# A change to a kernel

A Trainium2 kernel in raw Bass. Each change is traced through the code before it is run; then its result is given, and at the end why.

## The inputs

From the reference program:

~~~python
kernel_name = 'mk_xattn_seq_d1_seqx_r4_ac4c1b'
_drawn_inputs = setup_inputs
def setup_inputs(seed: int=0):
    np.random.seed(seed)
    _w = jnp.asarray
    def _rec_inputs():
        import jax
        import jax.numpy as jnp
        _rk = jax.random.key(seed)
        x = -0.0002928 + 1 * jax.random.normal(jax.random.fold_in(_rk, 1), (8, 256, 256), jnp.float32)
        _lenS = 256 - jax.random.randint(jax.random.fold_in(_rk, 7), (8,), 0, max(1, 256 // 4) + 1, jnp.int32)
        _lenS2 = 256 - jax.random.randint(jax.random.fold_in(_rk, 8), (8,), 0, max(1, 256 // 4) + 1, jnp.int32)
        _ctx_768P = jax.random.normal(jax.random.fold_in(_rk, 11), (8, 16, 192), jnp.float32)
        _ctx_768c = jax.random.dirichlet(jax.random.fold_in(_rk, 511), 0.3 * jnp.ones((16,), jnp.float32), (8, 256))
        _ctx_768t = jnp.einsum('bsk,bkd->bsd', _ctx_768c, _ctx_768P)
        _ctx_768t = _ctx_768t * jax.lax.rsqrt(jnp.mean(jnp.square(_ctx_768t)) + 1e-12) * 0.953939
        ctx_768 = 2.09791e-05 + 1.00001 * (_ctx_768t + 0.3 * jax.random.normal(jax.random.fold_in(_rk, 611), (8, 256, 192), jnp.float32))
        return (x, ctx_768)
    x, ctx_768 = _rec_inputs()
    def _L0_xattn_setup():
        import jax, jax.numpy as jnp
        import numpy as np
        D_Q, D_CTX, N_HEADS, HEAD_DIM = (256, 192, 16, 64)
        INNER = N_HEADS * HEAD_DIM
        EPS = 1e-05
        def _layernorm(x, gamma, beta):
            mu = jnp.mean(x, axis=-1, keepdims=True)
            var = jnp.var(x, axis=-1, keepdims=True)
            return (x - mu) * jax.lax.rsqrt(var + EPS) * gamma + beta
        key = jax.random.key(seed)
        ks = jax.random.split(key, 8)
        B, NQ, NC = (4, 256, 256)
        s_q = 1.0 / np.sqrt(D_Q)
        s_c = 1.0 / np.sqrt(D_CTX)
        s_i = 1.0 / np.sqrt(INNER)
        return {'x': jax.random.normal(ks[0], (B, NQ, D_Q), jnp.float32), 'context': jax.random.normal(ks[1], (B, NC, D_CTX), jnp.float32), 'Wq': jax.random.normal(ks[2], (D_Q, INNER), jnp.float32) * s_q, 'Wk': jax.random.normal(ks[3], (D_CTX, INNER), jnp.float32) * s_c, 'Wv': jax.random.normal(ks[4], (D_CTX, INNER), jnp.float32) * s_c, 'Wo': jax.random.normal(ks[5], (INNER, D_Q), jnp.float32) * s_i, 'bo': jnp.zeros((D_Q,), jnp.float32), 'gamma': jnp.ones((D_Q,), jnp.float32), 'beta': jnp.zeros((D_Q,), jnp.float32)}
    _L0_xattn_all = _L0_xattn_setup()
    _L0_xattn_in = {k: v for k, v in _L0_xattn_all.items() if k in ('Wq', 'Wk', 'Wv', 'Wo', 'bo', 'gamma', 'beta')}
    del _L0_xattn_all
    return {'x': x, 'ctx_768': ctx_768, 'L0_xattn_Wq': _L0_xattn_in['Wq'], 'L0_xattn_Wk': _L0_xattn_in['Wk'], 'L0_xattn_Wv': _L0_xattn_in['Wv'], 'L0_xattn_Wo': _L0_xattn_in['Wo'], 'L0_xattn_bo': _L0_xattn_in['bo'], 'L0_xattn_gamma': _L0_xattn_in['gamma'], 'L0_xattn_beta': _L0_xattn_in['beta']}
def setup_inputs(seed=0):
    import zlib
    import numpy as np
    out = dict(_drawn_inputs(seed))
    spreads = {'L0_xattn_bo': (0.0, 0.1), 'L0_xattn_gamma': (1.0, 0.2), 'L0_xattn_beta': (0.0, 0.309)}
    factors = {}
    for name, (base, spread) in spreads.items():
        noise = np.random.default_rng([zlib.crc32(name.encode()), seed]).standard_normal(out[name].shape)
        drawn = base * np.exp(spread * noise) if base else spread * noise
        out[name] = jnp.asarray(drawn.astype(out[name].dtype))
    for name, factor in factors.items():
        out[name] = (out[name] * factor).astype(out[name].dtype)
    return out
~~~

## The kernel

This version passes the check below. Parts that the changes do not touch are left out, as marked.

~~~python
import concourse.bass as bass
from concourse import mybir
from contextlib import ExitStack
import itertools
def cross_attention_block(nc, x, ctx_in, w_q, w_k, w_v, w_o, b_o, gamma, beta, out):
    fp32 = mybir.dt.float32
    fp32r = mybir.dt.float32r
    ALU = mybir.AluOpType
    ACT = mybir.ActivationFunctionType
    AX = mybir.AxisListType.X
    P = 128
    SEQS, ROWS, D = x.shape
    D_CTX = ctx_in.shape[2]
    INNER = w_q.shape[1]
    HEAD = 64
    HALF = P // 2
    PAIRS = INNER // P
    RT = ROWS // P
    DT = D // P
    EPS = 1e-5
    SCALE = HEAD ** -0.5
    GROUP = 4
    BATCH = 2
    HEADS = 2 * BATCH
    PER_SEQ = PAIRS // BATCH
    STEPS = SEQS * PER_SEQ
    LAST = STEPS + 2
    CT = 3
    CREST = D_CTX - P
# ... lines 30 to 33 left out
    QUART, PIECE = INNER // 4, INNER // 2
    QK_TILES = (K0, K0 + 1, Q0, Q0 + 1)
    def quarter(n):
        return [(i, n * QUART, (n + 1) * QUART) for i in QK_TILES]
    PIECES = quarter(0) + quarter(1) + [(i, 0, PIECE) for i in (V0, V0 + 1)]
# ... lines 39 to 41 left out
    FOR_K = {0: 2, 2: 6, 4: 12, 6: 17}
    FOR_Q = {0: 4, 2: 8, 4: 14, 6: 19}
    FOR_V = {0: 10, 1: 22}
    FOR_O = {0: 15, 1: 20, 2: 23, 3: 24}
    LO_VECTOR = (0, 4, 5, 9, 13, 19, 20, 21)
    LO_POOL = (1, 2, 3, 6, 7, 8, 10, 11, 12, 14, 15, 16, 17, 18, 22, 23)
    WARM = 6
    X_BUFS = 3
    SHIFT = 16
    V_HALF = GROUP * P // 2
    with ExitStack() as ctx:
        def sb(name, shape, dt=fp32):
            return ctx.enter_context(nc.sbuf_tensor(name, shape, dt))
        def bank(name):
            return ctx.enter_context(nc.psum_tensor(name, [P, 512], fp32))
        def sem(name):
            return ctx.enter_context(nc.semaphore(name))
# ... lines 59 to 66 left out
        ident = sb("ident", [P, P])
# ... lines 68 to 85 left out
        x_norm = sb("x_norm", [P, RT, D])
        x_bias = sb("x_bias", [P, 2, RT, D])
        h_full = sb("h_full", [P, DT, ROWS])
        prob = sb("prob", [P, HEADS, RT, ROWS])
# ... lines 90 to 97 left out
        rstd = sb("rstd", [P, RT])
        neg_max = sb("neg_max", [P, HEADS, RT])
        sums = sb("sums", [P, HEADS, RT])
        inv = sb("inv", [P, HEADS, RT])
        ring = [(bank(f"ring{2 * k}_ps"), bank(f"ring{2 * k + 1}_ps")) for k in range(3)]
        mix_ps = bank("mix_ps")
        o_ps = bank("o_ps")
        def qk_banks(u):
            return ring[u % 3 if u else 2]
        def score_bank(u, e):
            return ring[(u - e // 2) % 3][e % 2]
        def context_bank(b):
            return {0: ring[1][0], 1: o_ps}.get(b, mix_ps)
        x_banks = ring[0]
        def part(high, i, c0, c1):
            if i < V0:
                return (w_lo, w_hi)[high][:, i, c0:c1]
            if i < O0:
                return (wv_lo, wv_hi)[high][:, i - V0, c0:c1]
            return (wo_lo, wo_hi)[high][:, i - O0, c0:c1]
        def turned_half(e):
            pair = prob_t[:, e // 2 * 2:e // 2 * 2 + 2, :, :]
            return pair.rearrange("p h j (r x i) -> p (h j r) x i", x=2, i=HALF)[:, :, e % 2, :]
        w_in = [sem(f"w_in{i}") for i in range(len(PIECES))]
        x_loaded = [sem(f"x_loaded{k}") for k in range(X_BUFS)]
        c_loaded = [sem("c_loaded0"), sem("c_loaded1")]
        small_in = sem("small_in")
        bo_in = sem("bo_in")
        ident_zero = sem("ident_zero")
        consts_ready = sem("consts_ready")
        w_hi_ready = sem("w_hi_ready")
        w_lo_ready = sem("w_lo_ready")
        w_lo_pool_ready = sem("w_lo_pool_ready")
        stats_done = sem("stats_done")
        aggr_done = sem("aggr_done")
        var_ready = sem("var_ready")
        rstd_ready = sem("rstd_ready")
        x_norm_first = sem("x_norm_first")
        x_norm_ready = sem("x_norm_ready")
        x_bias_ready = sem("x_bias_ready")
        x_turned = sem("x_turned")
        c_turned = sem("c_turned")
        h_full_ready = sem("h_full_ready")
        h_hi_first = sem("h_hi_first")
        h_second = sem("h_second")
        h_hi_ready = sem("h_hi_ready")
        h_lo_ready = sem("h_lo_ready")
        c_hi_ready = sem("c_hi_ready")
        c_lo_ready = sem("c_lo_ready")
        c_rest_ready = sem("c_rest_ready")
        c_val_ready = sem("c_val_ready")
        projected = sem("projected")
        qk_hi_ready = sem("qk_hi_ready")
        qk_lo_ready = sem("qk_lo_ready")
        v_made = sem("v_made")
        v_ready = sem("v_ready")
        scores_made = sem("scores_made")
        max_ready = sem("max_ready")
        prob_ready = sem("prob_ready")
        inv_ready = sem("inv_ready")
        scaled_pool = sem("scaled_pool")
        scaled_vector = sem("scaled_vector")
        turned = sem("turned")
        prob_t_ready = [sem("prob_t_ready_even"), sem("prob_t_ready_odd")]
        mixed = sem("mixed")
        mix_hi_ready = sem("mix_hi_ready")
        mix_lo_ready = sem("mix_lo_ready")
        o_added = sem("o_added")
        y_part = sem("y_part")
        y_ready = sem("y_ready")
        y_free = [sem("y_free0"), sem("y_free1")]
        block = ctx.enter_context(nc.Block())
        def of_seq(u, offset, first=0):
            b, rest = divmod(u - offset, PER_SEQ)
            return b if rest == 0 and first <= b < SEQS else None
        def before(n, pieces):
            return sum(1 for piece in pieces if piece < n)
        def high_ready(engine, n):
            engine.wait_ge(w_hi_ready, n)
        def low_ready(engine, n):
            engine.wait_ge(w_lo_ready, before(n, LO_VECTOR))
            engine.wait_ge(w_lo_pool_ready, before(n, LO_POOL))
        LOAD, STATS, TURN_C, TURN_X, SPLIT_H, PUT = -5, -5, -4, -3, -2, PER_SEQ + 1
        @block.sync
        def _(sp):
            def load_weight(n):
                i, c0, c1 = PIECES[n]
                dst = w_raw[:, i, c0:c1]
                if i in (Q0, Q0 + 1):
                    sp.dma_start(dst, w_q[(i - Q0) * P:(i - Q0 + 1) * P, c0:c1])\
                        .then_inc(w_in[n], 16)
                elif i < O0:
                    w = w_k if i < Q0 else w_v
                    if i in (K0, V0):
                        sp.dma_start(dst, w[0:P, c0:c1]).then_inc(w_in[n], 16)
                    else:
                        for half in range(2):
                            sp.dma_start(w_raw[half * HALF:(half + 1) * HALF, i, c0:c1],
                                         w[P:D_CTX, c0:c1]).then_inc(w_in[n], 16)
                else:
                    first = ((i - O0) * GROUP + c0 // D) * P
                    rows = w_o[first:first + (c1 - c0) // D * P, :]
                    sp.dma_start(dst.rearrange("p (g n) -> p g n", n=D),
                                 rows.rearrange("(g p) n -> p g n", p=P)).then_inc(w_in[n], 16)
            def load_x(b):
                sp.dma_start(x_in[:, b % X_BUFS, :, :], x_v[b]).then_inc(x_loaded[b % X_BUFS], 16)
            def load_c(b):
                sp.dma_start(c_in[:, b % 2, :, :], c_v[b]).then_inc(c_loaded[b % 2], 16)
            load_x(0)
            for n in range(0, 10):
                load_weight(n)
            load_x(1)
            load_c(1)
            for n in range(10, len(PIECES)):
                load_weight(n)
            sp.dma_start(bo_b[:, :], b_o.partition_broadcast(P)).then_inc(bo_in, 16)
            def step(u):
                b = of_seq(u, LOAD, 2)
                if b is not None:
                    if b >= X_BUFS:
                        sp.wait_ge(x_norm_ready, b - X_BUFS + 1)
                        sp.wait_ge(x_bias_ready, b - X_BUFS + 1)
                    load_x(b)
                    sp.wait_ge(c_turned, b - 1)
                    load_c(b)
                b = of_seq(u, PUT)
                if u == LAST - 1:
                    sp.wait_ge(y_ready, SEQS)
                    sp.dma_start(y_v[SEQS - 1, :, 0, :], y_sb[:, b % 2, 0, :])\
                        .then_inc(y_free[b % 2], 16)
                elif b is not None:
                    sp.wait_ge(y_ready, b + 1)
                    sp.dma_start(y_v[b], y_sb[:, b % 2, :, :]).then_inc(y_free[b % 2], 16)
            for u in range(-1, LAST):
                step(u)
            sp.wait_ge(y_free[0], 16 * (SEQS // 2 + 1))
            sp.wait_ge(y_free[1], 16 * (SEQS // 2 + 2))
        @block.gpsimd
        def _(pool):
            pool.dma_start(gamma_c[:, :], gamma.rearrange("(t p) -> p t", p=P),
                           allow_slow_non_contiguous=True).then_inc(small_in, 16)
            pool.dma_start(beta_c[:, :], beta.rearrange("(t p) -> p t", p=P),
                           allow_slow_non_contiguous=True).then_inc(small_in, 16)
            nc.gpsimd.memset(ident[:, :], 0.0).then_inc(ident_zero, 1)
            nc.gpsimd.memset(neg_half[:, :], -0.5).then_inc(ident_zero, 1)
            pool.wait_ge(ident_zero, 2)
            nc.gpsimd.affine_select(out=ident[:, :], in_=ident[:, :], compare_op=ALU.not_equal,
                                    fill=1.0, base=0, pattern=[[-1, P]], channel_multiplier=1)\
                .then_inc(consts_ready, 1)
            def weight_lo(n):
                i, c0, c1 = PIECES[n]
                pool.wait_ge(w_hi_ready, n + 1)
                nc.gpsimd.tensor_tensor(part(False, i, c0, c1), w_raw[:, i, c0:c1],
                                        part(True, i, c0, c1).bitcast(fp32), ALU.subtract)\
                    .then_inc(w_lo_pool_ready, 1)
            def deviation(b):
                pool.wait_ge(var_ready, b + 1)
                nc.gpsimd.tensor_tensor(rstd[:, :], var_eps[:, :], neg_half[:, :], ALU.pow)\
                    .then_inc(rstd_ready, 1)
            def norm(b):
                pool.wait_ge(x_turned, b)
                pool.wait_ge(rstd_ready, b + 1)
                for r in range(RT):
                    last = nc.gpsimd.tensor_scalar(x_norm[:, r, :], x_in[:, b % X_BUFS, r, :],
                                                   mean_var[:, r, 0:1], rstd[:, r:r + 1],
                                                   ALU.subtract, ALU.mult)
                last.then_inc(x_norm_ready, 1)
            def context_for_values(b):
                if b >= 3:
                    pool.wait_ge(v_made, PER_SEQ * (b - 1))
                pool.wait_ge(c_lo_ready, b + 1)
                for k in range(CT):
                    last = nc.gpsimd.tensor_copy(c_val[:, b % 2, k, :], c_t[:, b % 2, k, :])
                last.then_inc(c_val_ready, 1)
            def bias(b):
                for r in range(RT):
                    last = nc.gpsimd.tensor_tensor(x_bias[:, b % 2, r, :], x_in[:, b % X_BUFS, r, :],
                                                   bo_b[:, :], ALU.add)
                last.then_inc(x_bias_ready, 1)
            deviation(0)
            for n in (1, 2, 3, 6, 7):
                weight_lo(n)
            weight_lo(8)
            def hidden_lo(b):
                pool.wait_ge(h_hi_ready, DT * b)
                for d in range(DT):
                    nc.gpsimd.tensor_tensor(h_lo[:, b % 2, d, :], h_full[:, d, :],
                                            h_hi[:, b % 2, d, :].bitcast(fp32),
                                            ALU.subtract).then_inc(h_lo_ready, 1)
            def step(u):
                if u == 1:
                    weight_lo(14)
                b = 1 if u == 1 else of_seq(u, TURN_C, 2)
                if b is not None:
                    deviation(b)
                    if b >= 2:
# ... lines 294 to 296 left out
                if 0 <= u < STEPS:
                    for e in range(HEADS - 1):
                        pool.wait_ge(inv_ready, HEADS * u + e + 1)
                        for r in range(RT):
                            last = nc.gpsimd.tensor_scalar(prob[:, e, r, :], prob[:, e, r, :],
# ... lines 302 to 304 left out
                if u == 1:
                    pool.wait_ge(scaled_vector, u + 1)
                for n in {0: (10, 11, 12), 1: (15, 16, 17, 18)}.get(u, ()):
                    weight_lo(n)
# ... lines 309 to 316 left out
                for b in (0, 1) if u == PER_SEQ else (of_seq(u, SPLIT_H, 2),):
                    if b is not None:
                        if b == 0:
                            pool.wait_ge(bo_in, 16)
                        if b >= 2:
                            pool.wait_ge(y_ready, b - 1)
                        pool.wait_ge(x_norm_ready, b + 1)
                        bias(b)
            for u in range(-1, LAST):
                step(u)
        @block.scalar
        def _(act):
            act.dma_start(c_in[:, 0, :, :], c_v[0]).then_inc(c_loaded[0], 16)
            def weight_hi(n):
                i, c0, c1 = PIECES[n]
                act.wait_ge(w_in[n], 32 if i in (K0 + 1, V0 + 1) else 16)
                nc.scalar.activation(part(True, i, c0, c1), w_raw[:, i, c0:c1], ACT.Copy)\
                    .then_inc(w_hi_ready, 1)
            def context_hi(b, ps):
                nc.scalar.activation(c_t[:, b % 2, 0, :], ps[:, 0:ROWS], ACT.Copy)
                nc.scalar.activation(c_t[HALF:P, b % 2, 1, :], ps[HALF:P, ROWS:2 * ROWS], ACT.Copy)\
                    .then_inc(c_hi_ready, 1)
            def context_again(b):
                act.wait_ge(c_hi_ready, b + 1)
                nc.scalar.activation(c_rest[:, b % 2, :], c_t[HALF:P, b % 2, 1, :], ACT.Copy)\
                    .then_inc(c_rest_ready, 1)
            def hidden(b, ps):
                for d in range(DT):
                    last = nc.scalar.activation(h_full[:, d, :], ps[:, d * ROWS:(d + 1) * ROWS],
                                                ACT.Identity, bias=beta_c[:, d:d + 1],
                                                scale=gamma_c[:, d:d + 1])
                    last.then_inc(h_full_ready, 1)
            weight_hi(0)
            act.wait_ge(c_turned, 1)
            context_hi(0, context_bank(0))
            for n in (1, 2, 3):
                weight_hi(n)
            act.wait_ge(small_in, 32)
            act.wait_ge(x_turned, 1)
            nc.scalar.activation(h_hi[:, 0, 0, :], x_banks[0][:, 0:ROWS], ACT.Identity,
                                 bias=beta_c[:, 0:1], scale=gamma_c[:, 0:1])\
# ... lines 358 to 363 left out
            def step(u):
                def values_out(n, ps):
                    act.wait_ge(v_made, n + 1)
                    nc.scalar.activation(v_sb[:, n // RT % 2, n % RT, :], ps[:, :], ACT.Copy)\
                        .then_inc(v_ready, 1)
                if u == 1:
                    weight_hi(14)
                def probabilities(e):
                    if 0 <= u < STEPS:
                        act.wait_ge(max_ready, HEADS * u + e + 1)
                        for r in range(RT):
                            last = nc.scalar.activation(prob[:, e, r, :],
                                                        score_bank(u, e)[:, r * ROWS:(r + 1) * ROWS],
                                                        ACT.Exp, bias=neg_max[:, e, r:r + 1],
                                                        accum_out=sums[:, e, r:r + 1])
                        last.then_inc(prob_ready, 1)
                def keys_hi(a):
                    t = BATCH * u + BATCH + a
                    if t < BATCH * STEPS:
                        act.wait_ge(projected, t + 1)
                        nc.scalar.activation(qk_hi[:, a, :, 0:ROWS],
                                             qk_banks(u + 1)[a][:, :].rearrange("p (a b) -> p a b", b=ROWS),
                                             ACT.Copy)\
                            .then_inc(qk_hi_ready, 1)
                probabilities(0)
                probabilities(1)
                if u == 1:
                    act.wait_ge(c_turned, 2)
                    context_hi(1, context_bank(1))
                if u == 2:
                    weight_hi(19)
                if u == STEPS:
                    for a in range(BATCH):
                        act.wait_ge(mixed, u + a)
                        nc.scalar.activation(mix_hi[:, a, :], (mix_ps, ring[2][0])[a][:, 0:ROWS],
                                             ACT.Copy).then_inc(mix_hi_ready, 1)
                elif 1 <= u < STEPS - 1:
                    act.wait_ge(mixed, u)
                    nc.scalar.activation(mix_hi[:, :, :].rearrange("p a b -> p (a b)"),
                                         mix_ps[:, :], ACT.Copy).then_inc(mix_hi_ready, 1)
                probabilities(2)
                keys_hi(0)
                if u == -1:
                    weight_hi(6)
                    weight_hi(7)
                if u == 2:
                    weight_hi(20)
                    weight_hi(21)
                if u >= 2:
                    keys_hi(1)
                probabilities(3)
                if u < 2:
                    keys_hi(1)
                if u == -1:
                    weight_hi(8)
                    weight_hi(9)
                    context_again(0)
                if u == 0:
                    values_out(0, mix_ps)
                    weight_hi(10)
                    weight_hi(11)
                    values_out(1, o_ps)
                if u == 1:
                    weight_hi(15)
                    weight_hi(16)
                def prepared():
                    b = of_seq(u, TURN_C, 2)
                    if b is not None:
                        act.wait_ge(c_turned, b + 1)
                        context_hi(b, context_bank(b))
                    b = of_seq(u, TURN_X, 1)
                    if b is not None:
                        act.wait_ge(h_lo_ready, DT * b)
                        act.wait_ge(x_turned, b + 1)
                        hidden(b, mix_ps)
                    if u == 2:
                        values_out(2, mix_ps)
                    if 2 <= u < STEPS - 1:
                        act.wait_ge(v_made, u + 2)
                        for k, ps in enumerate(qk_banks(u + 1)):
                            last = nc.scalar.activation(
                                v_sb[:, (u + 1) // RT % 2, (u + 1) % RT,
                                     k * V_HALF:(k + 1) * V_HALF],
                                ps[:, 0:V_HALF], ACT.Copy)
                        last.then_inc(v_ready, 1)
                if u != 1:
                    prepared()
                if 0 <= u < STEPS:
                    if u >= 1:
                        act.wait_ge(mixed, u)
                    for e in range(0, HEADS, 2):
                        act.wait_ge(turned, HEADS * u + e + 1)
                        nc.scalar.activation(turned_half(e), score_bank(u, e)[:, :]
                                             .rearrange("p (k i) -> p k i", i=HALF), ACT.Copy)\
                            .then_inc(prob_t_ready[0], 1)
                if u == 0:
                    weight_hi(12)
                    weight_hi(13)
                if u == 1:
                    prepared()
                    weight_hi(17)
                    weight_hi(18)
                if u == 2:
                    context_again(1)
                    weight_hi(22)
                if u == 3:
                    weight_hi(23)
                b = of_seq(u, TURN_C, 2)
                if b is not None:
                    context_again(b)
            for u in range(-1, LAST):
                step(u)
            act.wait_ge(y_ready, SEQS + 1)
            act.dma_start(y_v[SEQS - 1, :, 1, :], y_sb[:, 1, 1, :]).then_inc(y_free[1], 16)
        @block.vector
        def _(dve):
            for k in range(2):
                nc.vector.memset(y_sb[:, k, :, :], 0.0).then_inc(y_free[k], 16)
            def weight_lo(n):
                i, c0, c1 = PIECES[n]
                dve.wait_ge(w_hi_ready, n + 1)
                nc.vector.tensor_tensor(part(False, i, c0, c1), w_raw[:, i, c0:c1],
                                        part(True, i, c0, c1).bitcast(fp32), ALU.subtract)\
                    .then_inc(w_lo_ready, 1)
            def rows_statistics(b, r):
                k = b % X_BUFS
                dve.wait_ge(x_loaded[k], 16 * (b // X_BUFS + 1))
                nc.vector.bn_stats(bn[:, r, :], x_in[:, k, r, :]).then_inc(stats_done, 1)
            def variance(b):
                dve.wait_ge(stats_done, RT * (b + 1))
                nc.vector.memset(var_eps[:, :], 0.0)
                for r in range(RT):
                    last = nc.vector.bn_aggr(mean_var[:, r, :], bn[:, r, :])
                last.then_inc(aggr_done, 1)
            def deviation_base(b):
                dve.wait_ge(aggr_done, b + 1)
                nc.vector.tensor_scalar(var_eps[:, :], mean_var[:, :, 1], EPS, None, ALU.add)\
                    .then_inc(var_ready, 1)
            def statistics(b):
                for r in range(RT):
                    rows_statistics(b, r)
                variance(b)
                deviation_base(b)
            def norm(b, rows=range(RT)):
                dve.wait_ge(rstd_ready, b + 1)
                for r in rows:
                    last = nc.vector.tensor_scalar(x_norm[:, r, :], x_in[:, b, r, :],
                                                   mean_var[:, r, 0:1], rstd[:, r:r + 1],
                                                   ALU.subtract, ALU.mult)
                    if r == RT - 1:
                        last.then_inc(x_norm_ready, 1)
                    elif b == 0:
                        last.then_inc(x_norm_first, 1)
            def context_lo_wide(b, ps):
                nc.vector.tensor_tensor(c_t[:, b % 2, 2, :], ps[:, 0:ROWS],
                                        c_t[:, b % 2, 0, :].bitcast(fp32), ALU.subtract)
            def context_lo_narrow(b, ps):
                dve.wait_ge(c_hi_ready, b + 1)
                nc.vector.tensor_tensor(c_t[0:HALF, b % 2, 1, :], ps[HALF:P, ROWS:2 * ROWS],
                                        c_t[HALF:P, b % 2, 1, :].bitcast(fp32), ALU.subtract)\
                    .then_inc(c_lo_ready, 1)
            def context_lo(b, ps):
                dve.wait_ge(c_hi_ready, b + 1)
                context_lo_wide(b, ps)
                context_lo_narrow(b, ps)
# ... lines 529 to 534 left out
            dve.wait_ge(small_in, 32)
            dve.wait_ge(x_turned, 1)
            nc.vector.tensor_scalar(h_full[:, 1, :], x_banks[1][:, 0:ROWS], gamma_c[:, 1:2],
                                    beta_c[:, 1:2], ALU.mult, ALU.add).then_inc(h_second, 1)
# ... lines 539 to 544 left out
            nc.vector.tensor_tensor(h_lo[:, 0, 0, :], h_full[:, 0, :],
                                    h_hi[:, 0, 0, :].bitcast(fp32), ALU.subtract)\
                .then_inc(h_lo_ready, DT)
            def step(u):
                if u == STEPS:
# ... lines 550 to 562 left out
                def maximum(e):
                    if 0 <= u < STEPS:
                        dve.wait_ge(scores_made, HEADS * u + e + 1)
                        nc.vector.tensor_reduce(neg_max[:, e, :],
                                                score_bank(u, e)[:, :].rearrange("p (r j) -> p r j", r=RT),
                                                AX, ALU.max, negate=True).then_inc(max_ready, 1)
                def inverse(e):
                    if 0 <= u < STEPS:
                        dve.wait_ge(prob_ready, HEADS * u + e + 1)
                        nc.vector.reciprocal(inv[:, e, :], sums[:, e, :]).then_inc(inv_ready, 1)
                def last_head():
                    inverse(HEADS - 1)
                    if 0 <= u < STEPS:
                        dve.wait_ge(inv_ready, HEADS * u + HEADS)
                        for r in range(RT):
                            last = nc.vector.tensor_scalar(prob[:, HEADS - 1, r, :],
                                                           prob[:, HEADS - 1, r, :],
                                                           inv[:, HEADS - 1, r:r + 1], SCALE,
                                                           ALU.mult, ALU.mult)
                        last.then_inc(scaled_vector, 1)
                def keys_lo(a):
                    t = BATCH * u + BATCH + a
                    if t < BATCH * STEPS:
                        dve.wait_ge(qk_hi_ready, t + 1)
                        nc.vector.tensor_tensor(qk_lo[:, a, :, 0:ROWS],
                                                qk_banks(u + 1)[a][:, :]
                                                .rearrange("p (a b) -> p a b", b=ROWS),
                                                qk_hi[:, a, :, 0:ROWS].bitcast(fp32),
                                                ALU.subtract)\
                            .then_inc(qk_lo_ready, 1)
# ... lines 593 to 626 left out
                elif u == STEPS - 1:
                    dve.wait_ge(mixed, u)
                    nc.vector.tensor_copy(mix_hi[:, :, :].rearrange("p a b -> p (a b)"),
                                          mix_ps[:, :]).then_inc(mix_hi_ready, 1)
                    inverse(2)
                if 1 <= u < STEPS:
# ... lines 633 to 644 left out
                if u == 1:
                    dve.wait_ge(x_turned, 1)
                    norm(1, (0,))
                keys_lo(0)
# ... lines 649 to 669 left out
                if b is not None:
                    for d in range(DT):
                        dve.wait_ge(h_full_ready, DT * b + d)
                        nc.vector.tensor_copy(h_hi[:, b % 2, d, :], h_full[:, d, :])\
                            .then_inc(h_hi_ready, 1)
# ... lines 675 to 677 left out
                if 0 <= u < STEPS:
                    if u >= 1:
                        dve.wait_ge(mixed, u)
                    for e in range(1, HEADS, 2):
                        dve.wait_ge(turned, HEADS * u + e + 1)
                        nc.vector.tensor_copy(turned_half(e), score_bank(u, e)[:, :]
                                              .rearrange("p (k i) -> p k i", i=HALF))\
# ... lines 685 to 690 left out
        def _(pe):
            def context_products(high, low):
                tiles = ((0, 0), (1, 1), (0, 2))
                return [(high, i, k) for i, k in tiles] + [(low, i, k) for i, k in tiles[:2]]
            def keep_warm(times):
                for _ in range(times):
                    nc.tensor.transpose(o_ps[:, 0:P], ident[:, :], ident[:, :])
            def turn_c(b, ps):
                for d, first in enumerate((0, D_CTX - P)):
                    for r in range(RT):
                        last = nc.tensor.transpose(
                            ps[:, d * ROWS + r * P:d * ROWS + (r + 1) * P],
                            c_in[:, b % 2, r, first:first + P], ident[:, :])
                last.then_inc(c_turned, 1)
            def turn_x(banks, apart):
                for d in range(DT):
                    for r in range(RT):
                        last = nc.tensor.transpose(
                            banks[d][:, d * apart + r * P:d * apart + (r + 1) * P],
                            x_norm[:, r, d * P:(d + 1) * P], ident[:, :])
                last.then_inc(x_turned, 1)
            def scores(u):
                if u >= 3:
                    pe.wait_ge(v_ready, u + 1)
                for a in range(BATCH):
# ... lines 716 to 719 left out
                    if u == 0 and a == 1:
                        for k in range(BATCH):
                            keys(BATCH + k, k, parts=(1,))
                    pe.wait_ge(qk_lo_ready, BATCH * u + (a + 1 if u == 0 else BATCH))
                    if u >= 1 and a == 1:
                        for h in range(2):
# ... lines 726 to 737 left out
            def mix(w):
# ... lines 739 to 745 left out
                if b is not None:
                    pe.wait_ge(h_full_ready, DT * b + 1)
                for a in range(BATCH):
                    for h in range(2):
# ... lines 750 to 796 left out
            def queries(t, a):
# ... lines 798 to 805 left out
                elif p == 0:
                    pe.wait_ge(h_lo_ready, DT * b + DT)
                for n, (w, h) in enumerate(((w_hi, h_hi), (w_lo, h_hi), (w_hi, h_lo))):
                    if n == 1 and t in FOR_Q:
                        low_ready(pe, FOR_Q[t])
                    if n == 2 and t == 0:
                        pe.wait_ge(h_lo_ready, DT)
                    for d in range(DT):
                        last = nc.tensor.matmul(ps[:, ROWS:2 * ROWS],
# ... lines 815 to 818 left out
            def output(w):
# ... lines 820 to 827 left out
                if w == STEPS - 2:
                    pe.wait_ge(mix_hi_ready, w + 1)
                    for m, weights in ((mix_hi, (wo_hi, wo_lo)), (mix_lo, (wo_hi,))):
                        if m is mix_lo:
                            pe.wait_ge(mix_lo_ready, w + 1)
                        for a in range(BATCH):
                            o, cols = divmod(BATCH * s + a, GROUP)
                            cols = slice(cols * D, (cols + 1) * D)
                            for r in range(RT):
                                for wt in weights:
                                    last = nc.tensor.matmul(
                                        o_ps[:, r * D:(r + 1) * D], m[:, a, r * P:(r + 1) * P],
                                        wt[:, o, cols], start=False, stop=False,
                                        skip_group_check=True)
                    last.then_inc(o_added, 1)
                    return
                pe.wait_ge(mix_lo_ready, w + 1)
                for a in range(BATCH):
                    o, cols = divmod(BATCH * s + a, GROUP)
                    cols = slice(cols * D, (cols + 1) * D)
                    for r in range(RT):
                        passes = ((mix_hi, wo_hi), (mix_lo, wo_hi), (mix_hi, wo_lo))
                        for n, (m, wt) in enumerate(passes):
                            last = nc.tensor.matmul(
                                o_ps[:, r * D:(r + 1) * D], m[:, a, r * P:(r + 1) * P],
                                wt[:, o, cols], start=s == 0 and a == 0 and n == 0 and r == 0,
                                stop=s == PER_SEQ - 1 and a == BATCH - 1 and n == 2,
                                skip_group_check=True)
                last.then_inc(o_added, 1)
            def last_output():
                for a in range(BATCH):
                    o, cols = divmod(PAIRS - BATCH + a, GROUP)
                    cols = slice(cols * D, (cols + 1) * D)
                    pe.wait_ge(mix_hi_ready, STEPS + a)
                    for r in range(RT):
                        for n, wt in enumerate((wo_hi, wo_lo)):
                            nc.tensor.matmul((ring[2][1], ring[1][0])[r][:, 0:D],
                                             mix_hi[:, a, r * P:(r + 1) * P], wt[:, o, cols],
                                             start=a == 0 and n == 0, stop=False,
                                             skip_group_check=True)
                    pe.wait_ge(mix_lo_ready, STEPS + a)
                    for r in range(RT):
                        last = nc.tensor.matmul((ring[2][1], ring[1][0])[r][:, 0:D],
                                                mix_lo[:, a, r * P:(r + 1) * P], wo_hi[:, o, cols],
                                                start=False, stop=a == BATCH - 1,
                                                skip_group_check=True)
                        if a == BATCH - 1:
                            last.then_inc(o_added, 1)
            def turn(u):
                for a in range(BATCH):
                    pe.wait_ge(scaled_pool, (HEADS - 1) * u + 2 + a)
                    if a == BATCH - 1:
                        pe.wait_ge(scaled_vector, u + 1)
                    for k, (h, j, r) in enumerate(itertools.product(range(2), range(RT), range(RT))):
                        for half in range(2):
                            own = slice(half * HALF, (half + 1) * HALF)
                            last = nc.tensor.transpose(
                                score_bank(u, 2 * a + half)[:, k * HALF:(k + 1) * HALF],
                                prob[own, 2 * a + h, r, j * P:(j + 1) * P], ident[own, own])
                            if k == 2 * RT * RT - 1:
                                last.then_inc(turned, 1)
            def values(n, part=None):
                g, j = divmod(n, RT)
                b, half = divmod(g, 2)
                rows = slice(j * P, (j + 1) * P)
                if j == 0 and g in FOR_V and part != 1:
                    high_ready(pe, FOR_V[g])
                tiles = c_val if b else c_t
                if b:
                    pe.wait_ge(c_val_ready, b)
                passes = context_products(wv_hi, wv_lo)
                first = half * PIECE
                if n <= RT:
                    for m, (w, i, k) in enumerate(passes):
                        if part is not None and part != (w is wv_lo):
                            continue
                        if m == CT and j == 0:
                            low_ready(pe, FOR_V[g])
                        last = nc.tensor.matmul((mix_ps, o_ps, mix_ps)[n][:, :], tiles[:, b % 2, k, rows],
                                                w[:, i, first:first + PIECE],
                                                start=m == 0, stop=m == len(passes) - 1,
                                                skip_group_check=True)
                    if part != 0:
                        last.then_inc(v_made, 1)
                    return
                for a, ps in enumerate(qk_banks(n)):
                    pe.wait_ge(qk_lo_ready, BATCH * n + a + 1)
                    for m, (w, i, k) in enumerate(passes[:-1]):
                        if m == CT and j == 0 and g in FOR_V:
                            low_ready(pe, FOR_V[g])
                        nc.tensor.matmul(ps[:, 0:V_HALF], tiles[:, b % 2, k, rows],
                                         w[:, i, first + a * V_HALF:first + (a + 1) * V_HALF],
                                         start=m == 0, stop=False, skip_group_check=True)
                pe.wait_ge(c_rest_ready, b + 1)
                high = (c_rest[:, b % 2, rows], tiles[HALF:P, b % 2, 1, rows])
                for a, ps in enumerate(qk_banks(n)):
                    own = slice(a * HALF, (a + 1) * HALF)
                    last = nc.tensor.matmul(ps[:, 0:V_HALF], high[a],
                                            wv_lo[own, 1, first + a * V_HALF:first + (a + 1) * V_HALF],
                                            start=False, stop=True, skip_group_check=True)
                last.then_inc(v_made, 1)
# ... lines 929 to 932 left out
            keep_warm(WARM + WARM // 3)
            for r, norm_done in enumerate((x_norm_first, x_norm_ready)):
                pe.wait_ge(norm_done, 1)
                for d in range(DT):
                    last = nc.tensor.transpose(x_banks[d][:, r * P:(r + 1) * P],
                                               x_norm[:, r, d * P:(d + 1) * P], ident[:, :])
            last.then_inc(x_turned, 1)
            for a in range(BATCH):
                keys(a, a)
# ... lines 942 to 945 left out
            def step(u):
                if 0 <= u < STEPS:
                    scores(u)
                if 1 <= u < STEPS - 1:
                    keys_rest(u)
                if 1 <= u <= STEPS:
                    mix(u - 1)
                for a in range(BATCH):
                    t = BATCH * u + BATCH + a
                    if 0 <= u and t < BATCH * STEPS:
                        if u:
                            keys(t, a)
                        queries(t, a)
                if 1 <= u < STEPS:
                    output(u - 1)
                if u == STEPS:
                    last_output()
                if u == 0:
                    for part in range(2):
                        values(0, part)
                        values(1, part)
                if u == 1:
                    turn(u)
                b = of_seq(u, TURN_C, 2)
                if b is not None:
                    pe.wait_ge(c_loaded[b % 2], 16 * (b // 2 + 1))
                    turn_c(b, context_bank(b))
                b = of_seq(u, TURN_X, 1)
                if b is not None:
                    pe.wait_ge(x_norm_ready, b + 1)
                    turn_x((mix_ps, mix_ps), ROWS)
                if u == 2:
                    values(2)
                if 2 <= u < STEPS - 1:
                    values(u + 1)
                if u == 0 or 2 <= u < STEPS:
                    turn(u)
            for u in range(-1, LAST):
                step(u)
_INS = ["x", "ctx_768", "L0_xattn_Wq", "L0_xattn_Wk", "L0_xattn_Wv", "L0_xattn_Wo", "L0_xattn_bo",
        "L0_xattn_gamma", "L0_xattn_beta"]
_OUTS = [((8, 256, 256), "float32")]
def kernel(**inputs):
    import numpy as _np
    import concourse.bacc as _bacc
    from concourse import mybir as _mybir
    from concourse.bass_utils import run_bass_kernel_spmd as _run
    nc = _bacc.Bacc("TRN2", target_bir_lowering=False, num_devices=1)
    arrays, args = {}, []
    for name in _INS:
        a = _np.ascontiguousarray(inputs[name])
        arrays[f"in_{name}_dram"] = a
        args.append(nc.dram_tensor(f"in_{name}_dram", a.shape, _mybir.dt.from_np(a.dtype), kind="ExternalInput").ap())
    for i, (shape, dtype) in enumerate(_OUTS):
        dt = _mybir.dt.from_np(_np.dtype(dtype))
        args.append(nc.dram_tensor(f"out_{i}_dram", shape, dt, kind="ExternalOutput").ap())
    cross_attention_block(nc, *args)
    r = _run(nc, [arrays], core_ids=[0])
    return r.results[0]["out_0_dram"]
~~~

## The check

Each version is built for the chip and then run in the instruction-level simulator with its race detector on. The run must end, and the outputs must be finite and agree with the reference within bounds. A version can fail by a data race, a semaphore race, a deadlock, NaN or inf, wrong values, a read of memory that it has not written, or a refusal by the build. The simulator fills memory that was never written with NaN and refuses most reads of bytes that still belong to an earlier tile.

## Change 1, to the kernel above

~~~diff
--- before.py
+++ after.py
@@ -136,6 +136,7 @@
         x_norm_ready = sem("x_norm_ready")
         x_bias_ready = sem("x_bias_ready")
         x_turned = sem("x_turned")
+        x_turned_half = sem("x_turned_half")
         c_turned = sem("c_turned")
         h_full_ready = sem("h_full_ready")
         h_hi_first = sem("h_hi_first")
@@ -177,6 +178,12 @@
         def low_ready(engine, n):
             engine.wait_ge(w_lo_ready, before(n, LO_VECTOR))
             engine.wait_ge(w_lo_pool_ready, before(n, LO_POOL))
+        def x_inside(u):
+            return of_seq(u, TURN_X, 2)
+        def x_is_turned(engine, b):
+            engine.wait_ge(x_turned, min(b, 1) + 1)
+            if b >= 2:
+                engine.wait_ge(x_turned_half, 2 * (b - 1))
         LOAD, STATS, TURN_C, TURN_X, SPLIT_H, PUT = -5, -5, -4, -3, -2, PER_SEQ + 1
         @block.sync
         def _(sp):
@@ -255,7 +262,7 @@
                 nc.gpsimd.tensor_tensor(rstd[:, :], var_eps[:, :], neg_half[:, :], ALU.pow)\
                     .then_inc(rstd_ready, 1)
             def norm(b):
-                pool.wait_ge(x_turned, b)
+                x_is_turned(pool, b - 1)
                 pool.wait_ge(rstd_ready, b + 1)
                 for r in range(RT):
                     last = nc.gpsimd.tensor_scalar(x_norm[:, r, :], x_in[:, b % X_BUFS, r, :],
@@ -426,16 +433,17 @@
                 if u == 1:
                     weight_hi(15)
                     weight_hi(16)
+                def turned_x_out(b):
+                    act.wait_ge(h_lo_ready, DT * b)
+                    x_is_turned(act, b)
+                    hidden(b, mix_ps)
                 def prepared():
                     b = of_seq(u, TURN_C, 2)
                     if b is not None:
                         act.wait_ge(c_turned, b + 1)
                         context_hi(b, context_bank(b))
-                    b = of_seq(u, TURN_X, 1)
-                    if b is not None:
-                        act.wait_ge(h_lo_ready, DT * b)
-                        act.wait_ge(x_turned, b + 1)
-                        hidden(b, mix_ps)
+                    if u == 1:
+                        turned_x_out(1)
                     if u == 2:
                         values_out(2, mix_ps)
                     if 2 <= u < STEPS - 1:
@@ -452,10 +460,12 @@
                     if u >= 1:
                         act.wait_ge(mixed, u)
                     for e in range(0, HEADS, 2):
-                        act.wait_ge(turned, HEADS * u + e + 1)
+                        act.wait_ge(turned, HEADS * u + e + 1 + (e == 0 and x_inside(u) is not None))
                         nc.scalar.activation(turned_half(e), score_bank(u, e)[:, :]
                                              .rearrange("p (k i) -> p k i", i=HALF), ACT.Copy)\
                             .then_inc(prob_t_ready[0], 1)
+                        if e == 0 and x_inside(u) is not None:
+                            turned_x_out(x_inside(u))
                 if u == 0:
                     weight_hi(12)
                     weight_hi(13)
@@ -874,18 +884,45 @@
                         if a == BATCH - 1:
                             last.then_inc(o_added, 1)
             def turn(u):
+                def of_prob(a, k, half):
+                    h, j, r = k // (RT * RT), k // RT % RT, k % RT
+                    own = slice(half * HALF, (half + 1) * HALF)
+                    last = nc.tensor.transpose(
+                        score_bank(u, 2 * a + half)[:, k * HALF:(k + 1) * HALF],
+                        prob[own, 2 * a + h, r, j * P:(j + 1) * P], ident[own, own])
+                    if k == 2 * RT * RT - 1:
+                        last.then_inc(turned, 1)
+                def of_x(k, half):
+                    d, r = divmod(k, RT)
+                    own = slice(half * HALF, (half + 1) * HALF)
+                    first = d * ROWS + r * P + half * HALF
+                    last = nc.tensor.transpose(mix_ps[:, first:first + HALF],
+                                               x_norm[own, r, d * P:(d + 1) * P], ident[own, own])
+                    if k == DT * RT - 1:
+                        last.then_inc(x_turned_half, 1)
+                b = x_inside(u)
                 for a in range(BATCH):
                     pe.wait_ge(scaled_pool, (HEADS - 1) * u + 2 + a)
                     if a == BATCH - 1:
                         pe.wait_ge(scaled_vector, u + 1)
-                    for k, (h, j, r) in enumerate(itertools.product(range(2), range(RT), range(RT))):
+                    per_bank, of_x_bank = 2 * RT * RT, DT * RT
+                    if a == 0 and b is not None:
+                        pe.wait_ge(x_norm_ready, b + 1)
+                        for k in range(per_bank + of_x_bank):
+                            if k < of_x_bank:
+                                of_x(k, 0)
+                            else:
+                                of_prob(a, k - of_x_bank, 0)
+                            if k < per_bank:
+                                of_prob(a, k, 1)
+                            else:
+                                if k == per_bank:
+                                    pe.wait_ge(x_turned_half, 2 * (b - 2) + 1)
+                                of_x(k - per_bank, 1)
+                        continue
+                    for k in range(per_bank):
                         for half in range(2):
-                            own = slice(half * HALF, (half + 1) * HALF)
-                            last = nc.tensor.transpose(
-                                score_bank(u, 2 * a + half)[:, k * HALF:(k + 1) * HALF],
-                                prob[own, 2 * a + h, r, j * P:(j + 1) * P], ident[own, own])
-                            if k == 2 * RT * RT - 1:
-                                last.then_inc(turned, 1)
+                            of_prob(a, k, half)
             def values(n, part=None):
                 g, j = divmod(n, RT)
                 b, half = divmod(g, 2)
@@ -970,9 +1007,8 @@
                 if b is not None:
                     pe.wait_ge(c_loaded[b % 2], 16 * (b // 2 + 1))
                     turn_c(b, context_bank(b))
-                b = of_seq(u, TURN_X, 1)
-                if b is not None:
-                    pe.wait_ge(x_norm_ready, b + 1)
+                if u == 1:
+                    pe.wait_ge(x_norm_ready, 2)
                     turn_x((mix_ps, mix_ps), ROWS)
                 if u == 2:
                     values(2)
~~~

### Trace

1. Hunks in order.
   - New semaphore `x_turned_half`.
   - New helpers `x_inside` and `x_is_turned`.
   - `norm` on Pool waits through the helper.
   - Act: the read of turned x (`hidden`, mix_ps to h_full) stays in `prepared` only for u == 1. Otherwise it follows the e == 0 copy, whose `turned` wait rises by one.
   - PE: `turn` mixes half-row transposes of x_norm into mix_ps with those of prob.
   - PE: `turn_x` stays only for u == 1, so it no longer runs before `values(u + 1)` at later steps.

2. Constants: SEQS 8, RT = DT = 2, PER_SEQ 4, STEPS 32, HEADS 4, HALF 64. `x_inside(u)` has u + 3 = 4b with b from 2, so u = 5, 9, ..., 25 for b = 2..7. At u = 1 it gives None because first is 2. `TURN_X` is assigned below the helper but is looked up at call time, and all calls come later. One more semaphore on a list of roughly eighty is below the 256 on the core, of which some are reserved.

3. Semaphore totals. `x_turned` now stops at 2: the prologue gives 1 and `turn_x` at u = 1 gives 2. `x_turned_half` gains one per half, at `k == DT * RT - 1`, hence 2 at b = 2 and 12 at b = 7. `x_is_turned(engine, 2)` asks for x_turned 2 and half 2; b = 7 asks for 12. Pool `norm(2)` asks for `min(1, 1) + 1` = 2, and `norm(3)` adds half 2. So x_norm is overwritten only when both halves of the previous sequence are turned. Printed waits on x_turned elsewhere ask for 1. Whether an omitted line asks for more cannot be seen.

4. Does the split loop cover everything? per_bank = 8 and of_x_bank = 4, so there are 12 trips.
   - Trips 0-3: `of_x(k, 0)` and `of_prob(0, k, 1)`.
   - Trips 4-7: `of_prob(0, k - 4, 0)` and `of_prob(0, k, 1)`.
   - Trips 8-11: `of_prob(0, k - 4, 0)` and `of_x(k - 8, 1)`.

   Each half of prob runs k = 0..7 and each half of x runs 0..3. The index split h = k // 4, j = k // 2 % 2, r = k % 2 equals the old product order. `of_x` writes columns d*256 + r*128 + half*64 for 64 columns, from x_norm partitions of that half: all 512 columns, in the layout that `hidden` reads as `ps[:, d * ROWS:(d + 1) * ROWS]`. Operands are fp32 [64, 128] against ident[own, own], the form prob already uses.

5. Do two row tiles meet in one bank? The Trainium skill says that TensorE writes from different row tiles into one bank at the same time collide. Half 0 reads partitions 0-63, half 1 reads 64-127. In trips 0-3 half 0 is in mix_ps and half 1 in ring[u % 3][1]; in trips 4-7 the banks are ring[u % 3][0] and [1]; in trips 8-11 they are ring[u % 3][0] and mix_ps. Both halves of x do go to mix_ps, but before the first half-1 x transpose stands `pe.wait_ge(x_turned_half, 2 * (b - 2) + 1)`. At b = 2 that is 1, raised by `of_x(3, 0)`; at b = 7 it is 11, where ten came from earlier sequences. The writes are separated.

6. Is mix_ps free when half 0 starts at u = 5? `mix(4)` wrote it; Act reads it for mix_hi and the low part is made from it. `output(4)` is not the STEPS - 2 case and its printed body waits `mix_lo_ready` 5 before `turn(5)`. The line producing mix_lo is omitted, but this wait stood before the old `turn_x` too, and the new write is later in PE order. `values(6)` uses ring[0] at n = 6, not mix_ps. The next writer, `mix(5)`, waits `h_full_ready` DT*b + 1 behind the printed `if b is not None`. Act raises the same counts as before, so the read in `hidden` is closed off.

7. Does the order of `turned` break? In an x step, e = 1 finishes in trip 7 and e = 0 in trip 11, so the counts are 4u+1 for bank 1 and 4u+2 for bank 0. Act's e = 0 wait becomes 20 + 0 + 1 + 1 = 22 at u = 5, which is bank 0 done. DVE's e = 1 wait is 22 as well, later than needed but safe. The a = 1 group is unchanged: e = 2 at 23, e = 3 at 24. The Trainium skill states that matmuls complete in program order, so these counts identify the banks. In ordinary steps the added term is False and e = 0 waits 4u+1.

8. Could moving `hidden` later make a cycle? At u = 5 Act first waits v_made for `values(6)`, which PE now issues before x; that needs qk_lo_ready 14, from `keys_lo` on DVE. Then Act needs turned 22 and half 2. PE's a = 0 part needs scaled_pool 17, so Pool needs inv_ready 22, and x_norm_ready 3. It does not need scaled_vector. Act runs `hidden` before waiting for e = 2, so a = 1 is not in the path. DVE's h_hi copies wait for h_full, and are printed before its turned loop. `keys_lo(0)` is printed earlier; the place of `keys_lo(1)`, the inverses and `last_head` is partly omitted. Only the inverses of heads 0 and 1 and both `keys_lo` must precede that copy. No printed line puts one after it, so no cycle is shown.

9. Pool side of that path: the scaling loop at step u waits only on inv_ready. `norm(b)` needs only the previous sequence's turn, four steps back. The place of `hidden_lo` is omitted. Act's `h_lo_ready` DT*b concerns sequence b - 1, whose work belongs to earlier steps, so h_full is free to overwrite.

10. Removed waits: PE's `x_norm_ready, b + 1` is repeated inside `turn` before the first `of_x`; at u == 1 it is 2, the old value. In Act, `h_lo_ready` and the x wait both moved into `turned_x_out`. For u = 1, `prepared` still runs after the turned loop and calls `turned_x_out(1)`: h_lo_ready 2, x_turned 2, unchanged.

11. Ring neighbours: at u = 5 `values(6)` is in ring[0], a = 0 in ring[2], a = 1 in ring[1]. Act's read of mix_ps overlaps PE only in ring[1]. The fp32 transposes clear written-bits of mix_ps only, and the accumulating o_ps is another bank.

12. Weighing: the riskiest new access is half 1 of x into mix_ps behind half 0 from another row tile, closed by the wait on `x_turned_half` in trip 8, before the first half-1 x transpose. The swapped `turned` counts are matched by the added one. Remaining risk is a DVE or Pool wait order in omitted lines. The forecast is a pass.

Verdict before the run: it passes the check (chance of passing: 86 in 100).

### Result

The version passed the check. It also gave the right result on a Trainium2 chip.

## Why change 1 passed

A near version failed with a data race:

~~~text
PsumBankConflict: PSUM bank conflict (core 0): PE WRITE(mix_ps) and the earlier PE WRITE(mix_ps) both use PSUM bank 6, partitions 0-31, and nothing orders them: the earlier instruction is PE instruction #650 and engine PE is only synchronized with PE instructions through #621. PSUM collision: two Tensor Engine matmuls from different row tiles (stationary operands at SBUF partitions 0 and 64, tiling mode 64x128) write the same PSUM bank quadrant (partitions 0-127 and 0-127) without ordering. The PE array runs different row tiles of one tiling mode concurrently; on trn2 this is NRT error 1004 (PSUM_COLLISION) at 4 or more fp32 columns per matmul and silently wrong sums at 1-2 columns.
[cut]
~~~

From that version to this one:

~~~diff
--- before.py
+++ after.py
@@ -917,4 +917,6 @@
                                 of_prob(a, k, 1)
                             else:
+                                if k == per_bank:
+                                    pe.wait_ge(x_turned_half, 2 * (b - 2) + 1)
                                 of_x(k - per_bank, 1)
                         continue
~~~

The easiest place to break is the new mixing of row halves in `turn`. `of_x(k, 0)` reads `x_norm` partitions 0-63 and `of_x(k, 1)` reads 64-127, yet both write `mix_ps`. Trips 0-3 write half 0 of x there and trips 8-11 write half 1. Between them the trips pair different banks and hold no wait, so nothing else separates the two x groups.

The rule is in the Trainium skill on PSUM and again in the message: different row tiles of one tiling mode must not write one bank quadrant at the same time, and software must order them. The skill lets queue order start and complete matmuls in sequence, but the message shows that the checker does not accept this as the order between row tiles of one tiling mode that write one bank quadrant.

The near version lacks only `pe.wait_ge(x_turned_half, 2 * (b - 2) + 1)` before the first half-1 x transpose. Its message names two PE writes to `mix_ps`, bank 6, row tiles at SBUF partitions 0 and 64; the earlier write is PE instruction #650, and PE is synchronized with its own instructions only through #621. With the line, PE waits for the increment from `of_x(3, 0)`: value 1 at b = 2, 11 at b = 7. Other pairs meet in different banks, as `score_bank(u, 2 * a + half)` differs by half. This version was also right on the chip; no chip run of the near one is shown.

The trace in hindsight. Step 5 decided it, with the right rule, bank list and wait values (1, 11).

False in step 8: "Only the inverses of heads 0 and 1 and both `keys_lo` must precede that copy". Act also runs `probabilities(3)` before `prepared`, so DVE's maxima must come first too, max_ready 24 at u = 5.

False in step 9: `norm(b)` "needs only the previous sequence's turn". It also waits `rstd_ready` b + 1. "Four steps back" is right for the turns themselves (steps 1 and 5 for b = 2); the Pool call of `norm` is left out.

Step 11's "only in ring[1]" is unsupported: `scores(6)` waits v_ready 7, which Act raises before `hidden`, so PE may go on.

Steps 6, 8 and 9 lean on left-out lines; the pass settles their deadlock and ordering doubts for this input in the simulator.

To carry over. When half-row transposes of different tensors are interleaved on the PE array, list each trip's bank and row tile, and look for a wait or an explicit drain wherever both row tiles, in one tiling mode, reach one bank quadrant.
